# A change to a kernel

A Trainium2 kernel in raw Bass. Each change is traced through the code before it is run; then its result is given, and at the end why.

## The inputs

The reference program's inputs, by name, type and shape:

~~~text
x: float32 [32, 256, 256]
ctx_512: float32 [32, 120, 128]
L0_attn_x_r: float32 [256]
L0_attn_x_w: float32 [256]
L0_attn_x_k: float32 [256]
L0_attn_x_v: float32 [256]
L0_attn_x_a: float32 [256]
L0_attn_x_g: float32 [256]
L0_attn_k_k: float32 [256]
L0_attn_k_a: float32 [256]
L0_attn_r_k: float32 [16, 16]
L0_attn_W_r: float32 [256, 256]
L0_attn_W_k: float32 [256, 256]
L0_attn_W_v: float32 [256, 256]
L0_attn_W_o: float32 [256, 256]
L0_attn_w_lora_a: float32 [256, 64]
L0_attn_w_lora_b: float32 [64, 256]
L0_attn_w_lora_bias: float32 [256]
L0_attn_a_lora_a: float32 [256, 64]
L0_attn_a_lora_b: float32 [64, 256]
L0_attn_a_lora_bias: float32 [256]
L0_attn_g_lora_a: float32 [256, 128]
L0_attn_g_lora_b: float32 [128, 256]
L0_attn_g_lora_bias: float32 [256]
L0_attn_gn_weight: float32 [256]
L0_attn_gn_bias: float32 [256]
L0_xattn_Wq: float32 [256, 256]
L0_xattn_bq: float32 [256]
L0_xattn_Wk: float32 [128, 256]
L0_xattn_bk: float32 [256]
L0_xattn_Wv: float32 [128, 256]
L0_xattn_bv: float32 [256]
L0_xattn_Wo: float32 [256, 256]
L0_xattn_bo: float32 [256]
L0_ffn_moe_router: float32 [256, 8]
L0_ffn_moe_w13: float32 [8, 256, 1024]
L0_ffn_moe_w2: float32 [8, 512, 256]
~~~

## The kernel

This version passes the check below. Parts that the changes do not touch are left out, as marked.

~~~python
from contextlib import ExitStack
import concourse.bass as bass
from concourse import mybir
F32 = mybir.dt.float32
U32 = mybir.dt.uint32
I32 = mybir.dt.int32
ALU = mybir.AluOpType
ACT = mybir.ActivationFunctionType
AX = mybir.AxisListType
P = 128
B, T, C, H, D = 32, 256, 256, 16, 16
CC = C // P
TT = T // P
NT = B * TT
Q = P // B
HQ = H // Q
G = HQ * D
NC6 = 6
A_, B_, K_, V_, W_, R_ = range(NC6)
# ... lines 20 to 23 left out
SLOTT = 2 * B * T // P + NE
TB = 8
EPS = 1e-5
EXP_HALF = 0.6065306597126334
CUMS = 21
RW = C + 2
def decoder_kernel(nc, d, out):
    ctx = ExitStack()
    with ctx:
        def dram(name, shape):
            return nc.dram_tensor(name, shape, F32, kind="Internal").ap()
        coef_d = dram("coef_d", (B, Q, T, NC6 * G))
        bg_d = dram("bg_d", (B * T, 2 * C))
        o_d = dram("o_d", (B, Q, T, G))
        xs_d = dram("xs_d", (SLOTT * P, RW))
        x2_d = dram("x2_d", (B * T + P, C))
        def sb(name, shape, dt=F32):
            return ctx.enter_context(nc.sbuf_tensor(name, shape, dt))
# ... lines 42 to 48 left out
        ids = sb("ids", [P, NT + 1], I32)
        constants(nc, ident, nident, zero, ids, x2_d, s_const)
        mark = nc.snapshot_sems()
        project(nc, d, ident, coef_d, bg_d)
        reuse_semaphores(nc, mark)
        scan(nc, d, ident, nident, zero, coef_d, o_d, w13, xs_d, s_w13, s_xs0)
# ... lines 55 to 62 left out
        pair_experts = sb("pair_experts", [1, SLOTT // 2], I32)
# ... lines 64 to 70 left out
def constants(nc, ident, nident, zero, ids, x2_d, s_const):
    s_spare = nc.alloc_semaphore("s_spare")
    with nc.Block() as block:
        @block.gpsimd
        def _(pool):
# ... lines 76 to 86 left out
            pool.tensor_copy(zero[:, C:C + 1].bitcast(I32), ids[:, NT:NT + 1]).then_inc(s_const, 1)
        @block.sync
        def _(sp):
            sp.wait_ge(s_const, 1)
            sp.dma_start(x2_d[B * T:], zero[:, 0:C]).then_inc(s_spare, 16)
            sp.wait_ge(s_spare, 16)
def project(nc, d, ident, coef_d, bg_d):
    ctx = ExitStack()
    with ctx:
        def sb(name, shape, dt=F32):
            return ctx.enter_context(nc.sbuf_tensor(name, shape, dt))
        def ps(name, shape):
            return ctx.enter_context(nc.psum_tensor(name, shape, F32))
        def sem(name):
            return nc.alloc_semaphore(name)
        MIX = ("r", "k", "v", "w", "a")
        w_rkv = sb("w_rkv", [P, 3, CC, C])
# ... lines 104 to 107 left out
        wa_b = sb("wa_b", [P, 2 * C])
# ... lines 109 to 111 left out
        g_b = sb("g_b", [P, C])
        bias_wa = sb("bias_wa", [P, 2, C])
        bias_g = sb("bias_g", [P, C])
        kk_row = sb("kk_row", [P, C])
# ... lines 116 to 119 left out
        x_t = sb("x_t", [P, 2, CC, 1 + T])
        delta = sb("delta", [P, CC, T])
        mixed = sb("mixed", [P, 2, 3, CC, T])
        th = sb("th", [P, 2, T])
        sg = sb("sg", [P, 2, T])
        za = sb("za", [P, TT, 2 * C])
        wa = sb("wa", [P, TT, 2 * C])
# ... lines 127 to 139 stand in the diff
        u = sb("u", [P, TT, C])
        rr = sb("rr", [P, TT, C])
        bs = sb("bs", [P, TT, H])
        coef = sb("coef", [P, 2, TT, Q, NC6, G])
# ... lines 144 to 152 stand in the diff
        x_ld = [sem(f"p_x_ld{i}") for i in range(2)]
        stored = [sem(f"p_stored{i}") for i in range(2)]
        (xt, xt_ok, dlt, mix_ok, lora, th_ok, rv, g_m, wa_m, za_ok, kk0_ok, sq_ok, ss_ok, kk_ok,
         k_ok, g_ok, bs_ok, rv_ok, wa_ok, k_cp, u0_ok, u_ok, rr0_ok, rr_ok, b_ok, bonus_ok) = (
            sem("p_" + n) for n in (
# ... lines 158 to 166 stand in the diff
        def heads(ap):
            return ap.rearrange("p (h e) -> p h e", h=H)
        def over(ap):
            return ap.unsqueeze(2).broadcast_to([P, H, D])
        def hq(ap):
            return ap.rearrange("p (q g) -> p q g", q=Q)
        def wait(eng, sem_, value):
            if not (isinstance(value, int) and value <= 0):
# ... lines 175 to 186 stand in the diff
                pe.wait_ge(wload, 1)
                for m in range(CC):
                    for c in range(CC):
                        last = pe.transpose(xt_p[:, m, c * P:(c + 1) * P], w_rkv[:, 0, c, m * P:(m + 1) * P], ident[:])
                last.then_inc(wrt, 1)
                pe.wait_ge(wrt_ok, 1)
                for c in range(CC):
                    for m in range(CC):
                        last = pe.matmul(l_p[:, 0, c * RG:(c + 1) * RG], wr_t[:, m, c * P:(c + 1) * P], ga[:, m],
                                         start=m == 0, stop=m == CC - 1)
                last.then_inc(wrg, 1)
                pe.wait_ge(wrg_ok, 1)
# ... lines 199 to 205 stand in the diff
                    last.then_inc(xt, 1)
                def loras(b, s):
                    pe.wait_ge(xt_ok, b + 1)
                    wait(pe, th_ok, b * 2)
                    for sh in range(2):
                        for c in range(CC):
                            pe.matmul(l_p[:, 0], w_lora[:, sh, c], x_t[:, s, c, 1 - sh:1 - sh + T],
                                      start=sh == 0 and c == 0, stop=sh == 1 and c == CC - 1)
                    pe.wait_ge(mix_ok, b + 1)
# ... lines 215 to 250 stand in the diff
                batches(pe, products)
            @block.scalar
            def _(act):
                act.wait_ge(wrt, 1)
                act.copy(wr_t[:], xt_p[:]).then_inc(wrt_ok, 1)
                act.wait_ge(wrg, 1)
                act.copy(w_rg[:].rearrange("p c n -> p (c n)"), l_p[:, 0]).then_inc(wrg_ok, 1)
                act.wait_ge(zeroed, 2)
                def leave_x(b, s):
                    act.wait_ge(xt, b + 1)
                    wait(act, lora, b - 1)
                    wait(act, mix_ok, b - 1)
                    act.copy(x_t[:, s, :, 1:1 + T], xt_p[:]).then_inc(xt_ok, 1)
                def leave_loras(b, s):
                    act.wait_ge(lora, b + 1)
                    wait(act, wa_m, (b - 1) * TT)
# ... lines 267 to 304 stand in the diff
            @block.sync
            def _(sp):
                for n, name in enumerate(("W_r", "W_k", "W_v")):
                    sp.dma_start(w_rkv[:, n], d["L0_attn_" + name].rearrange("(c p) n -> p c n", p=P)).then_inc(wld, 16)
                sp.dma_start(lora_raw[:, :, 0:RL], d["L0_attn_w_lora_a"].rearrange("(c p) n -> p c n", p=P)).then_inc(wld, 16)
                sp.dma_start(lora_raw[:, :, RL:], d["L0_attn_a_lora_a"].rearrange("(c p) n -> p c n", p=P)).then_inc(wld, 16)
                sp.dma_start(ga[:], d["L0_attn_g_lora_a"].rearrange("(c p) n -> p c n", p=P)).then_inc(wld, 16)
                sp.dma_start(g_b[:], d["L0_attn_g_lora_b"]).then_inc(wld, 16)
                for n, m in enumerate(MIX):
                    sp.dma_start(mix_w[:, n], vec("x_" + m).rearrange("(c p) -> p c", p=P), allow_slow_non_contiguous=True).then_inc(wld, 16)
                for t, name in ((bias_wa[:, 0], "w_lora_bias"), (bias_wa[:, 1], "a_lora_bias"), (bias_g[:], "g_lora_bias"),
                                (kk_row[:], "k_k"), (ka_row[:], "k_a"), (rk_row[:], "r_k")):
                    sp.dma_start(t, vec(name).unsqueeze(0).broadcast_to([P, C])).then_inc(wld, 16)
                sp.wait_ge(zeroed, 1)
                sp.dma_start(wa_b[0:RL, 0:C], d["L0_attn_w_lora_b"]).then_inc(wld, 16)
                sp.dma_start(wa_b[RL:2 * RL, C:], d["L0_attn_a_lora_b"]).then_inc(wld, 16)
                sp.wait_ge(wld, 16 * 20)
                sp.sem_inc(wload, 1)
                def load_x(b, s):
                    wait(sp, xt, b - 1)
                    sp.dma_start(x_in[:, s], d["x"][bass.ds(b, 1)].rearrange("o (t p) c -> p (o t) c", p=P)).then_inc(x_ld[s], 16)
                def store_bg(b, s):
                    for t in range(TT):
                        n1 = b * TT + t + 1
# ... lines 329 to 352 stand in the diff
            def _(dve):
                dve.memset(wa_b[:], 0.0).then_inc(zeroed, 1)
                dve.memset(x_t[:, :, :, 0:1], 0.0).then_inc(zeroed, 1)
                for s in range(2):
                    dve.sem_inc(stored[s], 64)
                dve.wait_ge(wload, 1)
                dve.tensor_scalar(omx[:], mix_w[:], -1.0, 1.0, ALU.mult, ALU.add).then_inc(omx_ok, 1)
                dve.tensor_scalar(oma_row[:], ka_row[:], -1.0, 1.0, ALU.mult, ALU.add)
                dve.wait_ge(omx_ok, 1)
                for c in range(CC):
                    for n, col in ((3, slice(0, RL)), (4, slice(RL, 2 * RL))):
                        dve.tensor_scalar(w_lora[:, 0, c, col], lora_raw[:, c, col], omx[:, n, c:c + 1], None, ALU.mult)
                        last = dve.tensor_scalar(w_lora[:, 1, c, col], lora_raw[:, c, col], mix_w[:, n, c:c + 1], None, ALU.mult)
                last.then_inc(prep, 1)
# ... lines 367 to 430 stand in the diff
                halves = [[8, P // 8], [0, 8]]
                def less(ap):
                    return [[-a, n] for a, n in ap]
                count = [0]
                def keep(dst, src, pattern, base, cm):
                    pool.affine_select(out=dst, in_=src, compare_op=ALU.is_ge, fill=0.0, base=base,
                                       pattern=pattern, channel_multiplier=cm).then_inc(cum_ok, 1)
                    count[0] += 1
                    pool.wait_ge(cum_ok, count[0])
                def set_to(dst, value):
                    pool.memset(dst, value).then_inc(cum_ok, 1)
                    count[0] += 1
                    pool.wait_ge(cum_ok, count[0])
                for n in range(2):
                    set_to(cum[n][:], 1.0)
                    keep(cum[n][:], cum[n][:], blocks, -n, -1)
                    keep(cum[n][:], cum[n][:], less(halves), -4, 1)
# ... lines 448 to 450 left out
                    pool.tensor_tensor(cum[n][:], cum[n][:], cum_m[:], ALU.subtract).then_inc(cum_ok, 1)
                    count[0] += 1
                    pool.wait_ge(cum_ok, count[0])
                set_to(cum[1][:].rearrange("p (n k) -> p n k", k=8)[:, :, 0:1], 0.0)
                set_to(cum[2][:], 0.0)
# ... lines 456 to 458 left out
                for k, dst, base, cm, pattern in ((0, 0, 3, -1, [[8, P // 8]]), (7, 7, -4, 1, [[-8, P // 8]])):
                    keep(cum[2][:].rearrange("p (n k) -> p n k", k=8)[:, :, dst],
                         cum_m[:].rearrange("p (n k) -> p n k", k=8)[:, :, k], pattern, base, cm)
                assert count[0] == CUMS
                pool.wait_ge(prep, 1)
                def bonus(b, s):
                    for t in range(TT):
                        pool.wait_ge(bs_ok, b * TT + t + 1)
                        pool.tensor_tensor(bg[:, s, t, 0].rearrange("p (q h e) -> p q h e", q=Q, h=HQ),
# ... lines 468 to 478 stand in the diff
                    for t in range(TT):
# ... lines 480 to 498 stand in the diff
                    for t in range(TT):
# ... lines 500 to 507 stand in the diff
        def sb(name, shape, dt=F32):
            return ctx.enter_context(nc.sbuf_tensor(name, shape, dt))
        def sem(name):
            return nc.alloc_semaphore(name)
        def both(name):
            return [sem(f"c_{name}{h}") for h in range(2)]
# ... lines 514 to 517 left out
        RING = 2 * TB
        coef = sb("sc_coef", [P, RING * NC6, G])
# ... lines 520 to 528 left out
        ld, stored = both("ld"), both("stored")
        a_ok, prod_ok, u_ok, kept_ok, z_ok, x0_ok, x_ok, s_ok = (both(n) for n in "a prod u kept z x0 x s".split())
        prep_ok, o_m, o_ok = sem("c_prep"), sem("c_o_m"), sem("c_o")
# ... lines 532 to 535 left out
        coef_v = coef_d.rearrange("b q t f -> (b q) t f")
# ... lines 537 to 545 left out
        def pairs(eng, body):
            body(0, True, False)
            with eng.Fori(1, NBK // 2 - 1) as i:
                body(i, False, False)
            body(NBK // 2 - 1, False, True)
        def at(eng, value):
            return value if isinstance(value, int) else eng.snap(value)
        with nc.Block() as block:
            @block.sync
            def _(sp):
                def load(row, s):
                    sp.dma_start(coef[:, s * TB * NC6:(s + 1) * TB * NC6].rearrange("p (t n) g -> p t (n g)", t=TB),
                                 coef_v[:, bass.ds(row, TB)]).then_inc(ld[s], 16)
                def others(i):
                    sp.dma_start(w13[:, bass.ds(i * (2 * MD), 2 * MD)], w13_v[bass.ds(i * P, P)]).then_inc(s_w13, 16)
                    sp.dma_start(xs_v[:, bass.ds(i * ZN, ZN)], zero[:].unsqueeze(1).broadcast_to([P, ZN, RW])).then_inc(s_xs0, 16)
# ... lines 562 to 564 left out
                with sp.Fori(1, NBK // 2) as i:
                    for s in range(2):
                        row = sp.snap(i * RING + s * TB)
                        done = sp.snap(row - TB)
# ... lines 569 to 573 left out
            def _(pool):
                def outer_kv(r, h):
                    ins = pool.tensor_tensor(wide(x[:, r % 2, h]),
                                             by_i(coef[:, slot(r, V_)].rearrange("p (h f i) -> p h f i", h=HQ, f=2)[:, :, h]),
                                             by_j(coef[:, slot(r, K_)]), ALU.mult)
                    return ins
                def prepare(s):
                    n = s * TB
                    scaled = coef[:, slot(n, A_):slot(n, W_) + 1:W_ - A_]
                    pool.tensor_tensor(scaled, scaled, coef[:, slot(n - 1, W_)].unsqueeze(1).broadcast_to([P, 2, G]),
                                       ALU.mult).then_inc(prep_ok, 1)
                def steps(i, first, last):
                    for s in range(2):
                        for k in range(TB):
# ... lines 588 to 590 left out
                            for h in range(2):
                                if not (first and r == 0):
                                    pool.wait_ge(u_ok[h], t)
                                    pool.tensor_tensor(wide(z[:, h]), by_i(ou[:, U_AT, :, h]), by_j(coef[:, slot(r, B_)]),
# ... lines 595 to 605 left out
            def _(dve):
                def red(dst, src):
                    return dve.tensor_reduce(dst, src, AX.X, ALU.add)
                def read(r, h):
                    at_r = coef[:, slot(r, R_)].rearrange("p (h j) -> p j h", h=HQ).unsqueeze(3).broadcast_to([P, D, HQ, IH])
                    return dve.tensor_tensor(r_prod[:, r // TB, :, r % TB // 2, h].rearrange("p j (h i) -> p j h i", h=HQ),
                                             state[h][:].rearrange("p (h i j) -> p j h i", h=HQ, i=IH), at_r, ALU.mult)
                def steps(i, first, last):
                    for s in range(2):
                        for k in range(TB):
# ... lines 616 to 619 left out
                            before = (r - 1) % RING
                            summed = before % 2 == 1
                            if k == 0:
                                dve.wait_ge(prep_ok, at(dve, i * 2 + s))
                            if k == 1 and not first:
                                dve.wait_ge(stored[s], 16 * i)
                            if k == 2 and not first:
                                dve.wait_ge(o_m, at(dve, i * 2 + s - 1))
                            for h in range(2):
                                dve.wait_ge(s_ok[h], t)
                                if summed:
                                    dve.tensor_tensor(wide(prod[:, h, 1]), wide(state[h][:]), by_j(coef[:, slot(r, A_)]),
                                                      ALU.mult).then_inc(a_ok[h], 1)
                                    dve.wait_ge(a_ok[h], at(dve, i * TB + r // 2))
                                    red(ou[:, U_AT, :, h], prod[:, h, 1].rearrange("p (h i j) -> p h i j", h=HQ, j=D)).then_inc(u_ok[h], 1)
                                    read(before, h).then_inc(prod_ok[h], 1)
                                else:
# ... lines 637 to 640 left out
                                    red(ou[:, before:U_AT + 1:U_AT - before, :, h],
                                        prod[:, h].rearrange("p k (g j) -> p k g j", j=D)).then_inc(u_ok[h], 1)
# ... lines 643 to 690 left out
            def _(act):
                def leave(n, s, i, fresh):
                    act.wait_ge(o_m, at(act, n + 1))
                    if not fresh:
                        act.wait_ge(stored[s], 16 * i)
# ... lines 696 to 700 left out
                    act.wait_ge(u_ok[1], at(act, n * TB + TB - 1))
                    act.dma_start(o_v[:, bass.ds(n * TB, TB)],
                                  ou[:, s * TB:(s + 1) * TB].rearrange("p t h f e -> p t (h f e)")).then_inc(stored[s], 16)
# ... lines 704 to 709 left out
                for s in range(2):
                    act.wait_ge(stored[s], 16 * (NBK // 2))
def attend(nc, d, ident, o_d, bg_d, x2_d, logits):
    ctx = ExitStack()
    with ctx:
        def sb(name, shape, dt=F32):
            return ctx.enter_context(nc.sbuf_tensor(name, shape, dt))
        def ps(name, shape):
            return ctx.enter_context(nc.psum_tensor(name, shape, F32))
        HC = H // CC
        HB = HC // 2
        HV = HB * D
        SG = H // HB
        NU = TT * CC
        HW = 2 * D
# ... lines 725 to 745 left out
        sq = sb("a_sq", [P, TT, C])
        ss = sb("a_ss", [P, TT * H])
# ... lines 748 to 780 left out
        S = {n: nc.alloc_semaphore("a_" + n) for n in names.split()}
        def wait(eng, name, value):
            if not (isinstance(value, int) and value <= 0):
                eng.wait_ge(S[name], value)
# ... lines 785 to 788 left out
        def heads(ap):
            return ap.rearrange("p t (h e) -> p (t h) e", h=H)
        def over(ap):
            return ap.unsqueeze(2).broadcast_to([P, TT * H, D])
# ... lines 793 to 809 left out
        with nc.Block() as block:
            @block.sync
            def _(sp):
# ... lines 813 to 816 left out
                def load(j, par, g, a, b, c, r):
                    if g:
                        wait(sp, "oc", j)
                        for t in range(TT):
                            sp.dma_start(o_in[:, t], o_d[bass.ds(j, 1), :, t * P:(t + 1) * P].rearrange("o q p g -> p (o q) g")).then_inc(S["ld_o"], 16)
                    if a:
                        wait(sp, "y1", j - 1)
                        sp.dma_start(x_in[:], d["x"][bass.ds(j - 1, 1)].rearrange("o (t p) c -> p (o t) c", p=P)).then_inc(S["ld_x"], 16)
                        wait(sp, "ctx", j - 1)
                        sp.dma_start(ctx_in[:], d["ctx_512"][bass.ds(j - 1, 1)].rearrange("o k c -> (o k) c")).then_inc(S["ld_ctx"], 16)
                    if g:
                        wait(sp, "z", j)
                        sp.dma_start(bg_in[:].rearrange("p t k c -> p t (k c)"),
                                     bg_d[bass.ds(j * T, T)].rearrange("(t p) f -> p t f", p=P)).then_inc(S["ld_bg"], 16)
                rounds(sp, load)
            @block.tensor
            def _(pe):
# ... lines 834 to 846 left out
                def scores(b, par, u):
# ... lines 848 to 852 left out
                    for e in range(2):
                        rows = slice(e * HV, (e + 1) * HV)
# ... lines 855 to 873 left out
                def values(j, slot, f):
# ... lines 875 to 879 left out
                    for e in range(2):
                        for g in range(HB):
                            rows = slice(g * HW, (g + 1) * HW)
                            h = f * HC + g * 2 + e
                            pe.matmul(num_p[rows, cols], v_own[:, slot, h], p_t[:, h], start=e == 0, stop=e == 1)
                    for e in range(2):
                        for g in range(HB):
                            rows = slice(g * HW, (g + 1) * HW)
# ... lines 888 to 891 left out
                def round_(j, par, g, a, b, c, r):
# ... lines 893 to 934 left out
                    if c:
                        wait(pe, "at", j - 2)
                        if a:
                            wait(pe, "k_ok", j)
# ... lines 939 to 947 left out
            def _(act):
# ... lines 949 to 951 left out
                def leave_probs(b, t, gs):
                    for g in gs:
# ... lines 954 to 956 left out
                        act.copy(p_t[:, g * HB:(g + 1) * HB, t * P:(t + 1) * P], pt_p[g % 2][0:LKV]).then_inc(S["pt_ok"], 1)
                def exp(b, t, f):
                    wait(act, "sub", b * NU + t * CC + f + 1)
                    act.activation(pr[:, t, f], pr[:, t, f], ACT.Exp).then_inc(S["ex"], 1)
                def inverse_root(dst, mid, src, mid_s, done, value, scale):
                    act.activation(mid, src, ACT.Ln, bias=eps[:], scale=scale).then_inc(S[mid_s], 1)
                    wait(act, mid_s, value)
                    act.activation(dst, mid, ACT.Exp, scale=-0.5).then_inc(S[done], 1)
                def round_(j, par, g, a, b, c, r):
                    if a:
                        wait(act, "zt", j)
                        act.copy(flat(z_t[:]), a_p[:]).then_inc(S["zt_ok"], 1)
                    if r:
                        wait(act, "x2t", j - 3)
                        act.copy(flat(x2_t[:]), c_p[:]).then_inc(S["x2t_ok"], 1)
                        act.dma_start(x2_d[bass.ds((j - 4) * T, T)].rearrange("(t p) c -> p t c", p=P), x2[:]).then_inc(S["x2_st"], 16)
                    if b:
                        exp(j - 2, 0, 0)
                    if g:
                        wait(act, "oc", j + 1)
                        act.activation(flat(sq[:]), flat(oc[:]), ACT.Square).then_inc(S["sq"], 1)
                    if r:
                        wait(act, "lg", j - 3)
                        act.copy(logits[:, bass.ds((j - 4) * TT, TT)].rearrange("p t e -> p (t e)"), c_p[:, 0:TT * NE]).then_inc(S["lg_ok"], 1)
# ... lines 981 to 985 left out
                    if a:
                        wait(act, "ctx", j)
                        act.copy(ctx_t[:], c_p[:, 0:LKV]).then_inc(S["ctx_ok"], 1)
                    if c:
                        wait(act, "pv", j - 2)
                        act.activation(lden_t[:], den_p[:], ACT.Ln).then_inc(S["lden"], 1)
                        wait(act, "lden", j - 2)
                        wait(act, "at", j - 3)
                        act.activation(rden_t[:], lden_t[:], ACT.Exp, scale=-1.0).then_inc(S["rden"], 1)
                    if b:
                        leave_probs(j - 2, 0, range(0, 2))
                    if g:
                        wait(act, "ss", j + 1)
# ... lines 999 to 1002 left out
                    if a:
                        wait(act, "x1t", j)
                        act.copy(flat(x1_t[:]), a_p[:]).then_inc(S["x1t_ok"], 1)
# ... lines 1006 to 1019 left out
                act.wait_ge(S["x2_st"], B * 16)
            @block.vector
            def _(dve):
# ... lines 1023 to 1045 left out
                def shift(b, u):
# ... lines 1047 to 1051 left out
                    dve.tensor_reduce(m, view, AX.X, ALU.max).then_inc(S["mx"], 1)
# ... lines 1053 to 1055 left out
                    dve.tensor_tensor(pr[:, t, f].rearrange("p (e h) k -> p e h k", e=2), view,
                                      m.unsqueeze(3).broadcast_to([P, 2, HB, LKV]), ALU.subtract).then_inc(S["sub"], 1)
                def round_(j, par, g, a, b, c, r):
                    if g:
                        src = o_in[:].rearrange("p t q (h e) -> p (t q h) e", e=D)
                        wait(dve, "ld_o", (j + 1) * (16 * TT))
                        dve.tensor_reduce(mu[:], src, AX.X, ALU.add).then_inc(S["mu"], 1)
# ... lines 1063 to 1079 left out
                        dve.tensor_reduce(ss[:], heads(sq[:]), AX.X, ALU.add).then_inc(S["ss"], 1)
# ... lines 1081 to 1121 left out
            def _(pool):
                pool.memset(own[:], 1.0).then_inc(S["own"], 1)
                pool.wait_ge(S["own"], 1)
                for half in range(2):
                    rows = slice(half * HV, (half + 1) * HV)
# ... lines 1127 to 1129 left out
                for half in range(2):
                    rows = slice(half * HV, (half + 1) * HV)
# ... lines 1132 to 1162 left out
def dispatch(nc, d, logits, slots, gates, pair_experts, w2, s_w2):
    ctx = ExitStack()
    with ctx:
        def sb(name, shape, dt=F32):
            return ctx.enter_context(nc.sbuf_tensor(name, shape, dt))
        def sem(name):
            return nc.alloc_semaphore(name)
# ... lines 1170 to 1174 left out
        before = sb("before", [P, P])
# ... lines 1176 to 1181 left out
        both, tot = sb("both", FULL), sb("tot", FULL)
# ... lines 1183 to 1287 left out
def scatter(nc, x2_d, slots, gates, ids, xs_d, s_xs0):
    ctx = ExitStack()
    with ctx:
# ... lines 1291 to 1293 left out
        sem = nc.alloc_semaphore
# ... lines 1295 to 1335 left out
def experts(nc, ident, w13, w2, s_w13, s_w2, pair_experts, xs_d, x2_d):
    ctx = ExitStack()
    with ctx:
        def sb(name, shape, dt=F32):
            return ctx.enter_context(nc.sbuf_tensor(name, shape, dt))
        def ps(name, shape):
            return ctx.enter_context(nc.psum_tensor(name, shape, F32))
        def sem(name):
            return nc.alloc_semaphore(name)
        MC = MD // P
        x = sb("e_x", [P, 2, C])
        x_t = sb("e_x_t", [P, 2, CC, P])
# ... lines 1348 to 1352 left out
        xt_p = ps("e_xt_p", [P, 512])
# ... lines 1354 to 1359 left out
        xt, xt_ok, gate_m, up_m, silu_ok, h_ok, ht, ht_ok, y_m, y_ok, added, passed = (
            sem("e_" + n) for n in "xt xt_ok gate_m up_m silu_ok h_ok ht ht_ok y_m y_ok added passed".split())
        def wait(eng, sem_, value):
            if not (isinstance(value, int) and value <= 0):
                eng.wait_ge(sem_, value)
        def tiles(eng, body, experts_of=lambda i: None):
# ... lines 1366 to 1483 left out
def finish(nc, x2_d, out):
    ctx = ExitStack()
    with ctx:
        def sb(name, shape, dt=F32):
            return ctx.enter_context(nc.sbuf_tensor(name, shape, dt))
        def sem(name):
            return nc.alloc_semaphore(name)
        RING, GRP = 4, 4
# ... lines 1492 to 1499 left out
        stored = [sem(f"f_stored{i}") for i in range(RING)]
# ... lines 1501 to 1504 left out
        with nc.Block() as block:
# ... lines 1506 to 1539 left out
            def _(act):
                act.preload_act_table_set("natural_log_exp_and_others")
                act.wait_ge(eps_ok, 1)
                def store(g):
                    act.wait_ge(res_ok, g + 1)
                    act.dma_start(out_v[:, g * GRP:(g + 1) * GRP], res[:, g % RING]).then_inc(stored[g % RING], 16)
# ... lines 1546 to 1580 left out
~~~

## The check

Each version is built for the chip and then run in the instruction-level simulator with its race detector on. The run must end, and the outputs must be finite and agree with the reference within bounds. A version can fail by a data race, a semaphore race, a deadlock, NaN or inf, wrong values, a read of memory that it has not written, or a refusal by the build. The simulator fills memory that was never written with NaN and refuses most reads of bytes that still belong to an earlier tile.

## Change 1, to the kernel above

~~~diff
--- before.py
+++ after.py
@@ -127,13 +127,11 @@
         kk0 = sb("kk0", [P, TT, C])
         sq = sb("sq", [P, TT, C])
         ss = sb("ss", [P, TT, H])
+        lss = sb("lss", [P, TT, H])
         inv = sb("inv", [P, TT, H])
-        nt = sb("nt", [P, TT, H])
         kk = sb("kk", [P, TT, C])
-        r_raw = sb("r_raw", [P, TT, C])
+        r_raw = sb("r_raw", [P, 2, TT, C])
         lw = sb("lw", [P, TT, C])
-        e12 = sb("e12", [P, TT, 2, C])
-        e_inv = sb("e_inv", [P, TT, C])
         ae = sb("ae", [P, TT, C])
         cum = [sb(f"cum{i}", [P, P]) for i in range(3)]
         cum_m = sb("cum_m", [P, P])
@@ -144,9 +142,11 @@
         bg = sb("bg", [P, 2, TT, 2, C])
         xt_p = ps("xt_p", [P, CC, T])
         l_p = ps("l_p", [P, 2, T])
-        rv_p = [ps(f"rv_p{i}", [P, 2, C]) for i in range(TT)]
-        kg_p = [ps(f"kg_p{i}", [P, 2, C]) for i in range(TT)]
-        wa_p = [ps(f"wa_p{i}", [P, 2 * C]) for i in range(TT)]
+        rv_p = ps("rv_p", [P, 2, C])
+        kg_p = ps("kg_p", [P, 2, C])
+        wa_p = ps("wa_p", [P, 2 * C])
+        e12_p = [ps(f"e12_p{i}", [P, 2, C]) for i in range(TT)]
+        ew_p = ps("ew_p", [P, TT, C])
         wld, wload = sem("p_wld"), sem("p_wload")
         zeroed, omx_ok, prep, wrt, wrt_ok, wrg, wrg_ok = (
             sem(n) for n in ("p_zeroed", "p_omx", "p_prep", "p_wrt", "p_wrt_ok", "p_wrg", "p_wrg_ok"))
@@ -158,9 +158,10 @@
                 "xt", "xt_ok", "dlt", "mix_ok", "lora", "th_ok", "rv", "g_m", "wa_m", "za_ok", "kk0_ok",
                 "sq_ok", "ss_ok", "kk_ok", "k_ok", "g_ok", "bs_ok", "rv_ok", "wa_ok", "k_cp",
                 "u0_ok", "u_ok", "rr0_ok", "rr_ok", "b_ok", "bonus_ok"))
-        newton, NEWTON = sem("p_newton"), 12
-        cum_ok, lw_ok, lc, exp_ok, ae_ok, r_ok, a_ok = (
-            sem("p_" + n) for n in ("cum_ok", "lw_ok", "lc", "exp_ok", "ae_ok", "r_ok", "a_ok"))
+        cum_ok, lw_ok, lc, exp_ok, ae_ok, r_ok, a_ok, ssc_ok, lss_ok, inv_ok = (
+            sem("p_" + n) for n in ("cum_ok", "lw_ok", "lc", "exp_ok", "ae_ok", "r_ok", "a_ok", "ssc_ok", "lss_ok", "inv_ok"))
+        w_ok, ei_ok = sem("p_w_ok"), sem("p_ei_ok")
+        SS_UP = 2.0 ** 20
         def vec(name):
             v = d["L0_attn_" + name]
             return v if len(v.shape) == 1 else v.rearrange("h d -> (h d)")
@@ -175,12 +176,12 @@
                 eng.wait_ge(sem_, value)
         def batches(eng, body):
             for b in range(2):
-                body(b, b, 0, True)
+                body(b, b, 0, True, b >= 1, True)
             with eng.Fori(1, B // 2 - 1) as i:
                 for s in range(2):
-                    body(eng.snap(i * 2 + s), s, i, True)
-            for b in range(B - 2, B):
-                body(b, b % 2, b // 2, b < B - 1)
+                    body(eng.snap(i * 2 + s), s, i, True, True, True)
+            for b in range(B - 2, B + 1):
+                body(b, b % 2, b // 2, b < B - 1, True, b < B)
         with nc.Block() as block:
             @block.tensor
             def _(pe):
@@ -199,7 +200,7 @@
                 pe.wait_ge(prep, 1)
                 def turn_x(b, s, k):
                     pe.wait_ge(x_ld[s], (k + 1) * 16)
-                    wait(pe, xt_ok, b)
+                    wait(pe, mix_ok, b)
                     for t in range(TT):
                         for c in range(CC):
                             last = pe.transpose(xt_p[:, c, t * P:(t + 1) * P], x_in[:, s, t, c * P:(c + 1) * P], ident[:])
@@ -215,36 +216,37 @@
                     for c in range(CC):
                         last = pe.matmul(l_p[:, 1], w_rg[:, c], mixed[:, s, 0, c], start=c == 0, stop=c == CC - 1)
                     last.then_inc(lora, 1)
-                def products(b, s, i, more):
+                def decays(b):
+                    for t in range(TT):
+                        pe.wait_ge(lw_ok, b * TT + t + 1)
+                        wait(pe, u_ok, b * TT)
+                        for n in range(2):
+                            pe.matmul(e12_p[t][:, n], cum[n][:], lw[:, t], start=True, stop=True)
+                        pe.matmul(ew_p[:, t], cum[2][:], lw[:, t], start=True, stop=True).then_inc(lc, 1)
+                def products(b, s, i, more, prev, cur):
                     if more:
                         turn_x(b + 1, 1 - s, i + s)
-                    pe.wait_ge(th_ok, b * 2 + 2)
-                    for t in range(TT):
-                        tok = slice(t * P, (t + 1) * P)
-                        before = b * TT + t + 1 - TT
-                        wait(pe, exp_ok, before)
-                        wait(pe, k_cp, before)
-                        for c in range(CC):
-                            pe.matmul(kg_p[t][:, 0], mixed[:, s, 1, c, tok], w_rkv[:, 1, c], start=c == 0, stop=c == CC - 1)
-                        pe.matmul(kg_p[t][:, 1], sg[:, s, tok], g_b[:], start=True, stop=True).then_inc(g_m, 1)
-                        wait(pe, za_ok, before)
-                        pe.matmul(wa_p[t][:], th[:, s, tok], wa_b[:], start=True, stop=True).then_inc(wa_m, 1)
-                        wait(pe, rv_ok, before)
-                        for n, half in ((0, 0), (2, 1)):
+                    if prev:
+                        decays(b - 1)
+                    if cur:
+                        pe.wait_ge(th_ok, b * 2 + 2)
+                        for t in range(TT):
+                            tok = slice(t * P, (t + 1) * P)
+                            before = b * TT + t
+                            wait(pe, k_cp, before)
                             for c in range(CC):
-                                last = pe.matmul(rv_p[t][:, half], mixed[:, s, n, c, tok], w_rkv[:, n, c],
-                                                 start=c == 0, stop=c == CC - 1)
-                        last.then_inc(rv, 1)
+                                pe.matmul(kg_p[:, 0], mixed[:, s, 1, c, tok], w_rkv[:, 1, c], start=c == 0, stop=c == CC - 1)
+                            pe.matmul(kg_p[:, 1], sg[:, s, tok], g_b[:], start=True, stop=True).then_inc(g_m, 1)
+                            wait(pe, rv_ok, before)
+                            for n, half in ((0, 0), (2, 1)):
+                                for c in range(CC):
+                                    last = pe.matmul(rv_p[:, half], mixed[:, s, n, c, tok], w_rkv[:, n, c],
+                                                     start=c == 0, stop=c == CC - 1)
+                            last.then_inc(rv, 1)
+                            wait(pe, za_ok, before)
+                            pe.matmul(wa_p[:], th[:, s, tok], wa_b[:], start=True, stop=True).then_inc(wa_m, 1)
                     if more:
                         loras(b + 1, 1 - s)
-                    decays(b)
-                def decays(b):
-                    for t in range(TT):
-                        pe.wait_ge(g_ok, b * TT + t + 1)
-                        pe.wait_ge(lw_ok, b * TT + t + 1)
-                        for n in range(2):
-                            pe.matmul(wa_p[t][:, n * C:(n + 1) * C], cum[n][:], lw[:, t], start=True, stop=True)
-                        pe.matmul(kg_p[t][:, 1], cum[2][:], lw[:, t], start=True, stop=True).then_inc(lc, 1)
                 pe.wait_ge(cum_ok, CUMS)
                 turn_x(0, 0, 0)
                 loras(0, 0)
@@ -267,38 +269,50 @@
                     act.activation(th[0:RL, s], l_p[0:RL, 0], ACT.Tanh)
                     act.copy(th[RL:P, s], l_p[RL:P, 0]).then_inc(th_ok, 1)
                     act.activation(sg[:, s], l_p[:, 1], ACT.Sigmoid).then_inc(th_ok, 1)
-                def rows(b, s, i, more):
+                def exps(b, s):
+                    act.wait_ge(lc, b * TT + TT)
+                    for t in range(TT):
+                        act.activation(coef[:, s, t, :, W_], hq(ew_p[:, t]), ACT.Exp).then_inc(w_ok, 1)
+                        act.wait_ge(w_ok, b * TT + t + 1)
+                        act.activation(ew_p[:, t], e12_p[t][:, 0], ACT.Exp, scale=-1.0).then_inc(ei_ok, 1)
+                        act.wait_ge(ei_ok, b * TT + t + 1)
+                        last = act.activation(e12_p[t][:], e12_p[t][:], ACT.Exp)
+                    last.then_inc(exp_ok, 1)
+                def rows(b, s, i, more, prev, cur):
                     if more:
                         leave_x(b + 1, 1 - s)
-                    n = [b * TT + t + 1 for t in range(TT)]
-                    act.wait_ge(stored[s], (i + 1) * 64)
-                    for t in range(TT):
-                        act.wait_ge(kk0_ok, n[t])
-                        wait(act, ss_ok, n[t] - TT)
-                        act.activation(sq[:, t], kk0[:, t], ACT.Square).then_inc(sq_ok, 1)
-                        act.wait_ge(g_ok, n[t])
-                        act.copy(coef[:, s, t, :, K_], hq(kg_p[t][:, 0])).then_inc(k_cp, 1)
-                        act.wait_ge(za_ok, n[t])
-                        wait(act, b_ok, n[t] - TT)
-                        wait(act, u_ok, n[t] - TT)
-                        wait(act, ae_ok, n[t] - TT)
-                        act.activation(wa[:, t], za[:, t], ACT.Sigmoid).then_inc(wa_ok, 1)
-                        act.wait_ge(rv, n[t])
-                        wait(act, r_ok, n[t] - TT)
-                        act.copy(r_raw[:, t], rv_p[t][:, 0])
-                        act.copy(coef[:, s, t, :, V_], hq(rv_p[t][:, 1])).then_inc(rv_ok, 1)
+                    if prev:
+                        exps(b - 1, 1 - s)
+                    if cur:
+                        act.wait_ge(stored[s], (i + 1) * 64)
+                        for t in range(TT):
+                            n = b * TT + t + 1
+                            act.wait_ge(kk0_ok, n)
+                            wait(act, ss_ok, n - TT)
+                            act.activation(sq[:, t], kk0[:, t], ACT.Square).then_inc(sq_ok, 1)
+                            act.wait_ge(g_ok, n)
+                            act.copy(coef[:, s, t, :, K_], hq(kg_p[:, 0])).then_inc(k_cp, 1)
+                            act.wait_ge(rv, n)
+                            wait(act, r_ok, (b - 1) * TT)
+                            act.copy(r_raw[:, s, t], rv_p[:, 0])
+                            act.copy(coef[:, s, t, :, V_], hq(rv_p[:, 1])).then_inc(rv_ok, 1)
+                        wait(act, u0_ok, b * 4 - 2)
+                        wait(act, ae_ok, b * TT)
+                        for t in range(TT):
+                            act.wait_ge(za_ok, b * TT + t + 1)
+                            act.activation(wa[:, t], za[:, t], ACT.Sigmoid).then_inc(wa_ok, 1)
                     if more:
                         leave_loras(b + 1, 1 - s)
-                    for t in range(TT):
-                        act.wait_ge(wa_ok, n[t])
-                        act.activation(lw[:, t], wa[:, t, 0:C], ACT.Ln, scale=EXP_HALF).then_inc(lw_ok, 1)
-                    for t in range(TT):
-                        act.wait_ge(lc, n[t])
-                        wait(act, a_ok, n[t] - TT)
-                        wait(act, u_ok, n[t] - TT)
-                        act.activation(e12[:, t].rearrange("p k c -> p (k c)"), wa_p[t][:], ACT.Exp)
-                        act.activation(e_inv[:, t], wa_p[t][:, 0:C], ACT.Exp, scale=-1.0)
-                        act.activation(coef[:, s, t, :, W_], hq(kg_p[t][:, 1]), ACT.Exp).then_inc(exp_ok, 1)
+                    if cur:
+                        act.preload_act_table_set("natural_log_exp_and_others")
+                        for t in range(TT):
+                            act.wait_ge(wa_ok, b * TT + t + 1)
+                            act.activation(lw[:, t], wa[:, t, 0:C], ACT.Ln, scale=EXP_HALF).then_inc(lw_ok, 1)
+                        act.wait_ge(ssc_ok, b + 1)
+                        act.activation(lss[:], ss[:], ACT.Ln, scale=SS_UP).then_inc(lss_ok, 1)
+                        act.wait_ge(lss_ok, b + 1)
+                        wait(act, kk_ok, b * TT)
+                        act.activation(inv[:], lss[:], ACT.Exp, scale=-0.5).then_inc(inv_ok, 1)
                 leave_x(0, 0)
                 leave_loras(0, 0)
                 batches(act, rows)
@@ -329,24 +343,24 @@
                         sp.wait_ge(g_ok, n1)
                         sp.wait_ge(bonus_ok, n1)
                         sp.dma_start(bg_d[bass.ds((b * TT + t) * P, P)], bg[:, s, t].rearrange("p k c -> p (k c)")).then_inc(stored[s], 16)
-                def store(b, s, i, more):
+                def store(b, s, i, more, prev, cur):
                     if not (isinstance(b, int) and b + 2 >= B):
                         load_x(b + 2, s)
-                    if not (isinstance(b, int) and b == 0):
+                    if prev:
+                        sp.wait_ge(exp_ok, b)
+                        for t in range(TT):
+                            n1 = (b - 1) * TT + t + 1
+                            sp.wait_ge(rv_ok, n1)
+                            sp.wait_ge(r_ok, n1)
+                            sp.wait_ge(a_ok, n1)
+                            sp.wait_ge(k_ok, n1)
+                            sp.wait_ge(b_ok, n1)
+                            sp.dma_start(coef_d[bass.ds(b - 1, 1), :, t * P:(t + 1) * P].rearrange("o q t f -> t (o q) f"),
+                                         coef[:, 1 - s, t].rearrange("p q n g -> p q (n g)")).then_inc(stored[1 - s], 16)
                         store_bg(b - 1, 1 - s)
-                    for t in range(TT):
-                        n1 = b * TT + t + 1
-                        sp.wait_ge(exp_ok, n1)
-                        sp.wait_ge(r_ok, n1)
-                        sp.wait_ge(a_ok, n1)
-                        sp.wait_ge(k_ok, n1)
-                        sp.wait_ge(b_ok, n1)
-                        sp.dma_start(coef_d[bass.ds(b, 1), :, t * P:(t + 1) * P].rearrange("o q t f -> t (o q) f"),
-                                     coef[:, s, t].rearrange("p q n g -> p q (n g)")).then_inc(stored[s], 16)
                 load_x(0, 0)
                 load_x(1, 1)
                 batches(sp, store)
-                store_bg(B - 1, (B - 1) % 2)
                 for s in range(2):
                     sp.wait_ge(stored[s], 64 * (B // 2 + 1))
             @block.vector
@@ -367,64 +381,67 @@
                 def mix(b, s):
                     dve.wait_ge(xt_ok, b + 1)
                     wait(dve, mix_ok, b)
-                    dve.tensor_tensor(delta[:], x_t[:, s, :, 0:T], x_t[:, s, :, 1:1 + T], ALU.subtract).then_inc(dlt, 1)
+                    dve.tensor_tensor(delta[:], x_t[:, s, :, 0:T], xt_p[:], ALU.subtract).then_inc(dlt, 1)
                     dve.wait_ge(dlt, b + 1)
                     wait(dve, rv, (b - 1) * TT)
                     for n in range(3):
                         for c in range(CC):
                             last = dve.scalar_tensor_tensor(mixed[:, s, n, c], delta[:, c], mix_w[:, n, c:c + 1],
-                                                            x_t[:, s, c, 1:1 + T], ALU.mult, ALU.add)
+                                                            xt_p[:, c], ALU.mult, ALU.add)
                     last.then_inc(mix_ok, 1)
-                def bonus(b):
-                    wait(dve, bonus_ok, b * TT)
-                    for t in range(TT):
-                        dve.wait_ge(rr_ok, b * TT + t + 1)
-                        dve.tensor_reduce(bs[:, t], heads(rr[:, t]), AX.X, ALU.add).then_inc(bs_ok, 1)
-                def rows(b, s, i, more):
-                    if more:
-                        mix(b + 1, 1 - s)
-                    if not (isinstance(b, int) and b == 0):
-                        bonus(b - 1)
-                    b1 = b + 1
+                def scaled(b, s):
+                    a = [wa[:, t, C:2 * C] for t in range(TT)]
                     n = [b * TT + t + 1 for t in range(TT)]
-                    dve.wait_ge(stored[s], (i + 1) * 64)
-                    for t in range(TT):
-                        dve.wait_ge(g_m, n[t])
-                        wait(dve, kk_ok, n[t] - TT)
-                        dve.tensor_tensor(kk0[:, t], kg_p[t][:, 0], kk_row[:], ALU.mult).then_inc(kk0_ok, 1)
-                        dve.tensor_tensor(bg[:, s, t, 1], kg_p[t][:, 1], bias_g[:], ALU.add).then_inc(g_ok, 1)
-                        dve.wait_ge(wa_m, n[t])
-                        wait(dve, wa_ok, n[t] - TT)
-                        dve.tensor_tensor(za[:, t], wa_p[t][:], bias_wa[:].rearrange("p k c -> p (k c)"), ALU.add).then_inc(za_ok, 1)
-                    wait(dve, newton, b * NEWTON)
-                    for t in range(TT):
-                        dve.wait_ge(sq_ok, n[t])
-                        dve.tensor_reduce(ss[:, t], heads(sq[:, t]), AX.X, ALU.add).then_inc(ss_ok, 1)
-                    dve.wait_ge(ss_ok, b * TT + TT)
-                    dve.tensor_scalar(ss[:], ss[:], 1e-24, None, ALU.max).then_inc(newton, 1)
-                    dve.wait_ge(newton, b * NEWTON + 1)
-                    dve.tensor_scalar(inv[:].bitcast(I32), ss[:].bitcast(I32), 1, None, ALU.arith_shift_right).then_inc(newton, 1)
-                    dve.wait_ge(newton, b * NEWTON + 2)
-                    dve.tensor_scalar(inv[:].bitcast(I32), inv[:].bitcast(I32), -1.0, float(0x5f3759df), ALU.mult, ALU.add).then_inc(newton, 1)
-                    for k in range(3):
-                        dve.wait_ge(newton, b * NEWTON + 3 * k + 3)
-                        dve.tensor_tensor(nt[:], inv[:], inv[:], ALU.mult).then_inc(newton, 1)
-                        dve.wait_ge(newton, b * NEWTON + 3 * k + 4)
-                        dve.scalar_tensor_tensor(nt[:], nt[:], -0.5, ss[:], ALU.mult, ALU.mult).then_inc(newton, 1)
-                        dve.wait_ge(newton, b * NEWTON + 3 * k + 5)
-                        dve.scalar_tensor_tensor(inv[:], nt[:], 1.5, inv[:], ALU.add, ALU.mult).then_inc(newton, 1)
-                    dve.wait_ge(newton, b1 * NEWTON)
+                    dve.wait_ge(inv_ok, b + 1)
                     wait(dve, b_ok, b * TT)
-                    wait(dve, a_ok, b * TT)
-                    for t in range(TT):
-                        dve.tensor_tensor(heads(kk[:, t]), heads(kk0[:, t]), over(inv[:, t]), ALU.mult).then_inc(kk_ok, 1)
+                    for t in range(TT):
+                        dve.scalar_tensor_tensor(heads(kk[:, t]), heads(kk0[:, t]), SS_UP ** 0.5, over(inv[:, t]),
+                                                 ALU.mult, ALU.mult).then_inc(kk_ok, 1)
+                    dve.wait_ge(exp_ok, b + 1)
+                    for t in range(TT):
+                        dve.tensor_tensor(ae[:, t], a[t], ew_p[:, t], ALU.mult).then_inc(ae_ok, 1)
+                    for t in range(TT):
+                        dve.tensor_tensor(coef[:, s, t, :, R_], hq(r_raw[:, s, t]), hq(e12_p[t][:, 0]), ALU.mult).then_inc(r_ok, 1)
+                    for t in range(TT):
+                        dve.wait_ge(kk_ok, n[t])
+                        dve.tensor_tensor(coef[:, s, t, :, A_], hq(kk[:, t]), hq(e12_p[t][:, 1]), ALU.mult).then_inc(a_ok, 1)
+                    for t in range(TT):
+                        dve.wait_ge(u0_ok, b * 4 + t + 3)
+                        dve.tensor_tensor(u[:, t], u[:, t], ew_p[:, t], ALU.mult).then_inc(u_ok, 1)
                     for t in range(TT):
                         dve.wait_ge(u_ok, n[t])
                         dve.wait_ge(k_cp, n[t])
                         dve.tensor_tensor(coef[:, s, t, :, K_], coef[:, s, t, :, K_], hq(u[:, t]), ALU.mult).then_inc(k_ok, 1)
+                def bonus(b):
+                    wait(dve, bonus_ok, b * TT)
+                    for t in range(TT):
+                        dve.wait_ge(rr_ok, b * TT + t + 1)
+                        dve.tensor_reduce(bs[:, t], heads(rr[:, t]), AX.X, ALU.add).then_inc(bs_ok, 1)
+                def rows(b, s, i, more, prev, cur):
+                    if more:
+                        mix(b + 1, 1 - s)
+                    if prev:
+                        scaled(b - 1, 1 - s)
+                    if cur:
+                        dve.wait_ge(stored[s], (i + 1) * 64)
+                        for t in range(TT):
+                            n = b * TT + t + 1
+                            dve.wait_ge(g_m, n)
+                            dve.tensor_tensor(kk0[:, t], kg_p[:, 0], kk_row[:], ALU.mult).then_inc(kk0_ok, 1)
+                            dve.tensor_tensor(bg[:, s, t, 1], kg_p[:, 1], bias_g[:], ALU.add).then_inc(g_ok, 1)
+                            dve.wait_ge(wa_m, n)
+                            wait(dve, wa_ok, n - TT)
+                            dve.tensor_tensor(za[:, t], wa_p[:], bias_wa[:].rearrange("p k c -> p (k c)"), ALU.add).then_inc(za_ok, 1)
+                        wait(dve, lss_ok, b)
+                        for t in range(TT):
+                            dve.wait_ge(sq_ok, b * TT + t + 1)
+                            dve.tensor_reduce(ss[:, t], heads(sq[:, t]), AX.X, ALU.add).then_inc(ss_ok, 1)
+                        dve.wait_ge(ss_ok, b * TT + TT)
+                        dve.tensor_scalar(ss[:], ss[:], 1e-24, None, ALU.max).then_inc(ssc_ok, 1)
+                    if prev:
+                        bonus(b - 1)
                 mix(0, 0)
                 batches(dve, rows)
-                bonus(B - 1)
             @block.gpsimd
             def _(pool):
                 blocks = [[8, P // 8], [1, 8]]
@@ -468,11 +485,13 @@
                                            coef[:, s, t, :, V_].rearrange("p q (h e) -> p q h e", h=HQ),
                                            bs[:, t].rearrange("p (q h) -> p q h", q=Q).unsqueeze(3).broadcast_to([P, Q, HQ, D]),
                                            ALU.mult).then_inc(bonus_ok, 1)
-                def rows(b, s, i, more):
+                def rows(b_now, s_now, i, more, prev, cur):
+                    if not prev:
+                        return
+                    b, s = b_now - 1, 1 - s_now
                     n = [b * TT + t + 1 for t in range(TT)]
                     a = [wa[:, t, C:2 * C] for t in range(TT)]
-                    if not (isinstance(b, int) and b == 0):
-                        bonus(b - 1, 1 - s)
+                    wait(pool, k_ok, b * TT)
                     for t in range(TT):
                         pool.wait_ge(wa_ok, n[t])
                         pool.tensor_tensor(u[:, t], a[t], ka_row[:], ALU.mult).then_inc(u0_ok, 1)
@@ -480,19 +499,10 @@
                         pool.wait_ge(u0_ok, b * 4 + t + 1)
                         pool.tensor_tensor(u[:, t], u[:, t], oma_row[:], ALU.add).then_inc(u0_ok, 1)
                     for t in range(TT):
-                        pool.wait_ge(exp_ok, n[t])
-                        pool.wait_ge(u0_ok, b * 4 + t + 3)
-                        pool.tensor_tensor(u[:, t], u[:, t], e_inv[:, t], ALU.mult).then_inc(u_ok, 1)
-                        pool.tensor_tensor(ae[:, t], a[t], e_inv[:, t], ALU.mult).then_inc(ae_ok, 1)
-                    for t in range(TT):
-                        pool.wait_ge(rv_ok, n[t])
-                        pool.tensor_tensor(coef[:, s, t, :, R_], hq(r_raw[:, t]), hq(e12[:, t, 0]), ALU.mult).then_inc(r_ok, 1)
-                    for t in range(TT):
                         pool.wait_ge(kk_ok, n[t])
-                        pool.tensor_tensor(coef[:, s, t, :, A_], hq(kk[:, t]), hq(e12[:, t, 1]), ALU.mult).then_inc(a_ok, 1)
-                    for t in range(TT):
                         pool.wait_ge(ae_ok, n[t])
                         pool.tensor_tensor(coef[:, s, t, :, B_], hq(kk[:, t]), hq(ae[:, t]), ALU.mult).then_inc(b_ok, 1)
+                    wait(pool, bs_ok, b * TT)
                     for t in range(TT):
                         pool.wait_ge(r_ok, n[t])
                         pool.tensor_tensor(hq(rr[:, t]), coef[:, s, t, :, R_], hq(rk_row[:]), ALU.mult).then_inc(rr0_ok, 1)
@@ -500,8 +510,8 @@
                         pool.wait_ge(rr0_ok, n[t])
                         pool.wait_ge(k_ok, n[t])
                         pool.tensor_tensor(hq(rr[:, t]), hq(rr[:, t]), coef[:, s, t, :, K_], ALU.mult).then_inc(rr_ok, 1)
+                    bonus(b, s)
                 batches(pool, rows)
-                bonus(B - 1, (B - 1) % 2)
 def scan(nc, d, ident, nident, zero, coef_d, o_d, w13, xs_d, s_w13, s_xs0):
     ctx = ExitStack()
     with ctx:
~~~

### Trace

1. The diff, in order.
   - SBUF: `lss` is added. `nt`, `e12` and `e_inv` go. `r_raw` gains a two-slot axis.
   - PSUM: `rv_p`, `kg_p` and `wa_p` become single tiles. `e12_p[0..1]` and `ew_p` are new.
   - Semaphores: `newton` goes. `ssc_ok`, `lss_ok`, `inv_ok`, `w_ok` and `ei_ok` come.
   - `batches`: trips 0..32 with `prev` and `cur`.
   - PE: `turn_x` waits `mix_ok`. `decays(b - 1)` precedes the products of b.
   - ACT: `exps(b - 1)` works in PSUM, the sigmoids move, and Ln/Exp replace Newton.
   - SP: all stores of b-1 come in trip b.
   - DVE: `mix` reads `xt_p`, and `scaled` is new.
   - Pool: its work is delayed one trip, and it keeps the `u` start, B, `rr` and `bonus`.

2. Space. Each PSUM tile is 512 fp32, which is 2 KiB. The count is xt 1, l 1, rv 1, kg 1, wa 1, e12 2, ew 1, so exactly 8 banks. SBUF loses 4096+2048+128 bytes and gains 2048+128, so it shrinks.

3. `batches`. Trips 0 and 1 have `prev` False then True. The Fori gives i=1..14, b=2..29. The tail is b=30 (s=0, i=15), 31 (1, 15), 32 (0, 16). At 32, `cur` and `more` are False and `prev` handles batch 31 in slot 1. SP's `b + 2 >= B` suppresses loads. Every batch is handled once.

4. `xt_p`. Can PE overwrite it under DVE? `turn_x(b)` waits `mix_ok >= b`, which is mix(b-1) finished. That mix itself waited `xt_ok >= b`, so ACT's copy had ended too. DVE starts only after `xt_ok >= b + 1`, so ACT and DVE never share the bank at once. Each DVE op has one PSUM tensor beside `x_t` or `delta`, within the one-PSUM-input limit that the Trainium skill's PSUM page gives.

5. Single product banks. For b=0, t=1, PE waits `k_cp >= 1`. ACT's K copy follows `wait_ge(g_ok, n)`, so both DVE reads of `kg_p` have ended. That also keeps the ACT and DVE reads apart. `rv_p` is read only by ACT, and PE waits `rv_ok >= b*TT + t`. `wa_p` is read only by DVE, with `za_ok >= b*TT + t`. For b=5, t=0 those values are 10, which is all of batch 4. No overlap remains.

6. `e12_p` and `ew_p`. Both t halves of `ew_p` share a bank. Could ACT read t=0 while PE writes t=1? `act.wait_ge(lc, b * TT + TT)` waits for both. Each matmul is a whole group with start=True, so cleared bits do not harm the other half. ACT reads L2 into W, waits `w_ok`, writes exp(-L0) over it, waits `ei_ok`, then exponentiates `e12_p` in place. DVE waits `exp_ok >= b + 1`, issued after the second t. PE's next `decays(b)` waits `u_ok >= b*TT`. The u multiply of b-1 comes after ae, R and A on DVE's strict FIFO, and all PSUM readers precede it. The bank sequence is closed.

7. Removed `rv_ok` wait on Pool. Who orders `r_raw` and V? DVE's R uses `r_raw` after `exp_ok >= b + 1`, which ACT signals in trip b+1, behind the `rv_ok` copies of trip b. Pool's bonus reads V after `bs_ok`, from DVE past that same wait. SP has an explicit `wait_ge(rv_ok, n1)`. The `r_raw[:, s]` slot is rewritten after `r_ok >= (b-1)*TT`, which is batch b-2 finished.

8. `wa`. The next sigmoid must wait for three readers. The Pool u start increments `u0_ok` to (b-1)*4+2 = b*4-2, exactly the waited number. DVE's ae is covered by `ae_ok >= b*TT`, and Ln is ACT's own earlier read, covered by ACT's own wait on `lss_ok`, which a later activation increments. For b=1 the values are 2 and 2. DVE's own read of `wa` follows `exp_ok`, later than the sigmoid. `za` is protected by `wa_ok >= n - TT`.

9. The norm. DVE reduces into `ss`, waits `ss_ok`, clamps with `ssc_ok`. ACT waits `ssc_ok`, takes Ln with scale 2^20, waits `lss_ok`, then Exp with -0.5. The multiplier `SS_UP ** 0.5` = 1024 restores ss^-1/2. The smallest Ln argument is about 1e-18, so it is finite. `ss` reuse waits `lss_ok >= b`. `inv` reuse waits `kk_ok >= b*TT`. `sq` reuse waits `ss_ok`. `kk0` of b is rewritten after `scaled(b-1)`, which itself waits `kk_ok`, and ACT's square had been waited through `sq_ok`.

10. Remaining buffers. `kk` and `ae` wait `b_ok >= b*TT`. A is now computed by DVE itself, after `kk_ok`. Pool rewrites `u` after `k_ok >= b*TT`. DVE's u multiply waits `u0_ok >= b*4+t+3`, the second Pool step, and K waits `u_ok` and `k_cp`. `rr` waits `bs_ok`, and `bs` waits `bonus_ok`. `lw` is rewritten after `exps(b-1)` waited `lc`. `mixed` waits `rv >= (b-1)*TT`. Pool touches no PSUM tile.

11. Coef slots. ACT and DVE wait `stored[s] >= (i+1)*64` in trip b. Pool's writes follow `kk_ok` or `bs_ok`, after DVE's wait. Each batch gives four increments of 16. For b=2, 128 means seed 64 plus batch 0, stored in SP trip 1. The end total is 64 + 16*64 = 64*17, as awaited. Batch b cannot add increments before those waits pass.

12. Cycle test, trip b=1. PE `turn_x(2)` needs mix(1) from DVE trip 0, and x(2) loaded in SP trip 0. Then decays(0) needs `lw_ok` from ACT trip 0. ACT exps(0) feeds DVE scaled(0), with `inv_ok` from ACT trip 0 and u0 from Pool trip 1. PE's products need k_cp, rv_ok and za_ok of earlier t. DVE then reaches bonus(0), Pool's rr needs only scaled(0), and SP needs bonus(0). Loras(2) needs mix(2), first in DVE trip 1. Could SP starve PE? x(3) is issued in SP trip 1 before any store wait. In trip 32 only scaled(31), bonus(31) and stores run. No cycle appears.

13. Build questions. `preload_act_table_set` is already called in `finish`; the mid-body placement precedes Ln and Exp. Semaphores grow by four. ACT and DVE outputs in PSUM are fp32. In-place activation has equal patterns. Nothing printed suggests refusal.

14. Weighing. No fault was found. The riskiest new access is the in-place reuse of `ew_p` and `e12_p` by three engines, closed by `wait(pe, u_ok, b * TT)`, `act.wait_ge(lc, b * TT + TT)` and `dve.wait_ge(exp_ok, b + 1)`. The forecast is a pass, with residual doubt on the builder's treatment of the table preload in the loop.

Verdict before the run: it passes the check (chance of passing: 88 in 100).

### Result

The version passed the check. It also gave the right result on a Trainium2 chip.

## Why change 1 passed

A near version failed with a data race:

~~~text
PsumBankConflict: PSUM bank conflict (core 0): Activation READ(ew_p) and the earlier PE WRITE(ew_p) both use PSUM bank 7, partitions 0-31, and nothing orders them: the earlier instruction is PE instruction #54 and engine Activation is only synchronized with PE instructions through #51.
Prior Instruction I-161 :  PE Matmult out=[dt.float32@ew_p_set+256:[[512, 128], [1, 256]]] in=[dt.float32@lw_set+256:[[512, 128], [1, 256]], dt.float32@cum2_set:[[128, 128], [1, 128]]] start_tensor_calc=True stop_tensor_calc=True tile_size=(128, 128) tile_position=(0, 0)  update:S[p_lc]++1
[cut]
~~~

From that version to this one:

~~~diff
--- before.py
+++ after.py
@@ -271,6 +271,6 @@
                     act.activation(sg[:, s], l_p[:, 1], ACT.Sigmoid).then_inc(th_ok, 1)
                 def exps(b, s):
-                    for t in range(TT):
-                        act.wait_ge(lc, b * TT + t + 1)
+                    act.wait_ge(lc, b * TT + TT)
+                    for t in range(TT):
                         act.activation(coef[:, s, t, :, W_], hq(ew_p[:, t]), ACT.Exp).then_inc(w_ok, 1)
                         act.wait_ge(w_ok, b * TT + t + 1)
~~~

The easiest place to break is `ew_p`. It is `[P, TT, C]` fp32, so both `t` halves fill one 2 KiB bank. Without a wait for both, ACT could read the `t` = 0 half while PE still writes the `t` = 1 half. `act.wait_ge(lc, b * TT + TT)`, placed before the loop in `exps`, closes this: for b = 0 it asks for 2, the increment on the second `ew_p` matmul.

The near version waited `lc >= b * TT + t + 1` inside the loop. At `t` = 0 that is 1, met by the third matmul of `t` = 0. The message fits: Activation was synchronized through PE instruction #51, and the conflicting write is #54, three matmuls later. I-161 writes `ew_p_set+256`, the `t` = 1 half, with `update:S[p_lc]++1`. The columns are disjoint, yet the bank is shared. The deciding rule is in the message and also on the Trainium skill's PSUM page: accesses by two engines to one bank and quadrant need ordering, whatever the address.

In the other direction, `wait(pe, u_ok, b * TT)` holds the next `decays` until DVE's last PSUM read of the batch before. ACT's reads end before DVE's `dve.wait_ge(exp_ok, b + 1)` passes. Elsewhere `mix_ok` guards `xt_p`, and `k_cp`, `rv_ok` and `za_ok` guard the single product banks.

The trace in hindsight. Step 6 decided it. It asked whether ACT could read `t` = 0 of `ew_p` while PE writes `t` = 1, noted that both halves share a bank, and closed it with `act.wait_ge(lc, b * TT + TT)`, the very line the near version lacked. Recounted: eight 2 KiB banks, `b*4-2` = 2 at b = 1, 64 + 16*64 = 64*17, four semaphores net. Step 12 is false in one sentence: in trip 32 not only scaled(31), bonus(31) and stores run, since PE also runs `decays(31)`, ACT runs `exps(31)` and Pool does its work on batch 31. This adds no cycle, because `decays(31)` waits only for `lw_ok` and `u_ok` from trip 31. No other step affects the verdict. The result settles step 14's doubt about `preload_act_table_set` inside the loop: the build took it and the values agree, on the chip as well. Step 12's cycle test is confirmed by the run ending.

To carry over. When per-`t` products are packed into one PSUM tile that fits a single bank, check that the first reader on another engine waits for the last matmul into the whole bank, not only for the half it reads.
